# A change to a kernel

A Trainium2 kernel in raw Bass. Each change is traced through the code before it is run; then its result is given, and at the end why.

## The inputs

The reference program's inputs, by name, type and shape:

~~~text
x: float32 [512, 512]
src: int32 [8192]
dst: int32 [8192]
edge_attr_8: float32 [8192, 8]
L0_gnn_Wq: float32 [512, 512]
L0_gnn_bq: float32 [512]
L0_gnn_Wk: float32 [512, 512]
L0_gnn_bk: float32 [512]
L0_gnn_Wv: float32 [512, 512]
L0_gnn_bv: float32 [512]
L0_gnn_Wo: float32 [512, 512]
L0_gnn_bo: float32 [512]
L0_gnn_ln1_g: float32 [512]
L0_gnn_ln1_b: float32 [512]
L0_gnn_ln2_g: float32 [512]
L0_gnn_ln2_b: float32 [512]
L0_gnn_W1: float32 [512, 1024]
L0_gnn_b1: float32 [1024]
L0_gnn_W2: float32 [1024, 512]
L0_gnn_b2: float32 [512]
L1_gnn_W_l: float32 [512, 512]
L1_gnn_b_l: float32 [512]
L1_gnn_W_r: float32 [512, 512]
L1_gnn_gamma: float32 [512]
L1_gnn_beta: float32 [512]
L2_gnn_W1: float32 [512, 1024]
L2_gnn_b1: float32 [1024]
L2_gnn_W2: float32 [1024, 512]
L2_gnn_b2: float32 [512]
L3_gnn_eps: float32 []
L3_gnn_W1: float32 [512, 512]
L3_gnn_b1: float32 [512]
L3_gnn_W2: float32 [512, 512]
L3_gnn_b2: float32 [512]
L3_gnn_gamma: float32 [512]
L3_gnn_beta: float32 [512]
~~~

## The kernel

This version passes the check below. Parts that the changes do not touch are left out, as marked.

~~~python
from collections import namedtuple
from contextlib import ExitStack
import concourse.bass as bass
from concourse import mybir
ALU = mybir.AluOpType
ACT = mybir.ActivationFunctionType
AX = mybir.AxisListType
F32 = mybir.dt.float32
F32R = mybir.dt.float32r
BF16 = mybir.dt.bfloat16
F16 = mybir.dt.float16
I32 = mybir.dt.int32
U16 = mybir.dt.uint16
P = 128
N = 512
D = 512
F = 1024
H = 8
HP = H // 2
DH = D // H
E = 8192
NT = N // P
FT = F // P
ET = E // P
BW = 14
NBK = -(-N // BW)
KW = H + 1
BROWS = BW * KW
# ... lines 29 to 31 left out
assert NT * TAKEN + NT * LEFT == N and LEFT * NT <= BW and NBK == NT * BLOCKS + 1
SLOTS = 100
GROUP = 4
NG = SLOTS // GROUP
RING = 2
ACC = 4
STAGES = 3
# ... lines 39 to 44 stand in the diff
HIGHEST = 3e38
UNITS = NT * H // 2
HELD = 8
W_SHIFT = 60.0
TINY = 1e-37
COLS = {}
for _name, _tiles in (("bq", NT), ("bk", NT), ("ln1_g", NT), ("ln1_b", NT), ("ln2_g", NT), ("ln2_b", NT),
                      ("b1_0", FT), ("b_l", NT), ("gamma1", NT), ("beta1", NT), ("b1_2", FT), ("b1_3", NT)):
    COLS[_name] = (sum(t for _, t in COLS.values()), _tiles)
N_COLS = sum(t for _, t in COLS.values())
ROWS = ("bv", "bo", "b2_0", "b2_2", "b2_3", "gamma3", "beta3")
Place = namedtuple("Place", ("full", "rounded"))
def gnn_kernel(nc, x, src, dst, bias, eps, cols, rows, wq, wk, wv, wo, w1_0, w2_0,
               wl_t, wr_t, w1_2, w2_2, w1_3t, w2_3t, out):
    ctx = ExitStack()
    with ctx:
        def sb(name, shape, dt=F32):
            return ctx.enter_context(nc.sbuf_tensor(name, shape, dt))
        def sb_rounded(name, shape):
            at = nc.sbuf_base
            assert at % 32 == 0
# ... lines 66 to 76 left out
        k_t, k_t_r = sb_rounded("k_t", [P, NT, N])
        v_sb, v_sb_r = sb_rounded("v_sb", [P, NT, H, DH + 1])
        c1, c1_r = sb_rounded("c1", [P, NT, N])
        wide, wide_r = sb_rounded("wide", [P, FT, N])
        big, big_r = sb_rounded("big", [P, NT * KW, N])
# ... lines 82 to 86 left out
        iota_f = sb("iota_f", [P, N])
        ident_b = sb("ident_b", [P, P], BF16)
        before = sb("before", [P, P])
# ... lines 90 to 98 left out
        pairs_i = sb("pairs_i", [1, 1], I32)
        ends_u = sb("ends_u", [1, NBK + 3], U16)
        rows_u = sb("rows_u", [1, SLOTS], U16)
        rounds_i = sb("rounds_i", [1, 1], I32)
# ... lines 103 to 110 left out
        eps_c = sb("eps_c", [P, 1])
        gin_c = sb("gin_c", [P, 1])
        stats = sb("stats", [P, NT, 6])
        stats2 = sb("stats2", [P, NT, 2, 6])
        rcnt_c = sb("rcnt_c", [P, NT])
        mv = sb("mv", [P, NT, 2])
        std = sb("std", [P, NT])
# ... lines 118 to 123 stand in the diff
        steps = rcnt_sb[:, 0:1 + SLOTS]
        def both(view, full, rounded):
            return Place(view(full), view(rounded))
        late = row_bc[:, 1:, :].rearrange("p a n -> p (a n)")
        at, cuts = 0, {}
        for name, words in (("mask", SLOTS * BW), ("bias", HP * P), ("src", P), ("dst", P), ("low", P),
                            ("hot", SLOTS), ("pick", 2 * SLOTS), ("order", 2 * ET)):
# ... lines 131 to 140 left out
        idx_src = z_flat[0:ET, 0:P].bitcast(I32)
        idx_dst = z_flat[0:ET, P:2 * P].bitcast(I32)
# ... lines 143 to 149 left out
        wp = wslot_r[:, 3, :, :].rearrange("p t n -> p (t n)")[:, 0:SLOTS * 2 * KW].rearrange(
            "p (s a k) -> p s a k", a=2, k=KW)
        st_ring = c1_r[:, :, :].rearrange("p t n -> p (t n)")[:, 0:RING * GROUP * 2 * BROWS].rearrange(
            "p (g a w k) -> p g a w k", g=RING, w=BW, k=KW)
        hot_ring = wide_r[:, 0:RING * GROUP, :].rearrange("p (g s) n -> p g s n", g=RING)
        c2 = wslot[:, 0, :, :]
        by_head = big[:, :, :].rearrange("p (t k) n -> p t k n", k=KW)
        counts = by_head[:, :, H, :]
        warm = ident_b[:, :].unsqueeze(1).broadcast_to([P, N // P, P])
        no_edge = t_sb
        q_hi, q_lo, k_lo = x_sb_r, q_t_r, k_t_r
        k_hi = wslot_r[:, 0, :, :]
# ... lines 162 to 167 stand in the diff
        z_at = both(lambda a: a[:, :, :], z_sb, z_sb_r)
        t_at = both(lambda a: a[:, :, :], t_sb, t_sb_r)
        LAST_BANKS = (3, 0, 1, 2)
        FF1_BANKS = (6, 7, 4, 5, 0, 1, 2, 3)
        spare_at = both(lambda a: a[:, :, :, :].rearrange("p t h d -> p (t h d)")[:, 0:NT * D].rearrange(
            "p (t n) -> p t n", t=NT), v_sb, v_sb_r)
        t_lo = both(lambda a: a[:, 3, :, :], wslot, wslot_r)
        wide_at = both(lambda a: a[:, :, :], wide, wide_r)
        wide_lo = both(lambda a: a[:, 1:3, :, :].rearrange("p s t n -> p (s t) n"), wslot, wslot_r)
        c1_hi, c1_lo = both(lambda a: a[:, :, :], q_t, q_t_r), both(lambda a: a[:, :, :], k_t, k_t_r)
        c2_hi = t_lo
        c2_lo = both(lambda a: a[:, 0, :, :], wslot, wslot_r)
        def unit(n):
            return both(lambda a: a[:, n * FT:(n + 1) * FT, :], big, big_r)
        weights = {"w1_0": (unit(0), unit(1)), "w2_0": (unit(2), unit(3)), "w_lr": (unit(0), unit(1)),
                   "w1_2": (unit(2), unit(3)), "w2_2": (unit(0), unit(1)), "w_3": (unit(2), unit(3))}
        def colp(name, t):
            a, _ = COLS[name]
# ... lines 186 to 188 left out
        acc = ctx.enter_context(nc.psum_tensor("acc", [P, ACC * N], F32))
        bank = [acc[:, i * N:(i + 1) * N] for i in range(ACC)]
        bank += [ctx.enter_context(nc.psum_tensor(f"bank{i}", [P, N], F32)) for i in range(ACC, 8)]
        S = {name: sem(name) for name in (
# ... lines 193 to 197 left out
            "rcnt_ready", "dinv_ready", "c1_parts_ready", "loops_added", "c2_hi_ready", "mean_ready",
# ... lines 199 to 201 left out
            "x_sums", "z_scalar", "w_hi", "pick_zeros", "meets_ready", "ranks_mm", "ranks_ready", "ends_mm", "ends_ready", "rounds_ready", "slots_ready", "slots_mm",
            "picks_ready", "rows_ready", "picks_mm", "weights_mm", "weights_read", "round_steps", "built", "pair_mm", "pair_steps",
            "evacuated", "staged", "b_out0", "b_out1", "b_out2", "c2_in", "qkv_mm",
            "qkv_ready",
            "c1_ready", "no_edge_ready", "bv_in", "b_ready", "qk_steps", "st_mm", "lows_found", "e_ready", "e_turned",
            "p_ready", "pv_mm", "x_again", "att_ready", "wo_mm", "ff1_mm",
# ... lines 208 to 214 stand in the diff
                            ("gin_mid", NT)):
            hi_by, lo_by = "scalar", "vector"
            hi_by, lo_by = "hi_" + hi_by, "lo_" + lo_by
            parts[name] = (hi_by, made[hi_by], lo_by, made[lo_by])
            made[hi_by] += tiles
            made[lo_by] += tiles
        qkv_group = [g for g, steps in enumerate([7, 4, 3] + [2] * 13 + [0, 2, 0, 2, 0, 2, 0] + [2]) for _ in range(steps)]
        Z_BANKS = (3, 0, 4, 5)
        LAST_V = range(3 * NT - 2, 3 * NT)
        assert qkv_group[NT * LAST_V[0] - 1] + RING < NG - 1
# ... lines 225 to 235 left out
        def _(sp):
            for t in range(NT):
                sp.dma_start(x_sb[:, t, :], x[t * P:(t + 1) * P, :]).then_inc(S[f"x_in{t}"], 16)
            sp.dma_start(wslot[:, 0, :, :], k_major(wq)).then_inc(S["wq_in"], 16)
            sp.dma_start(wslot[:, 1, :, :], k_major(wk)).then_inc(S["wk_in"], 16)
            sp.dma_start(wslot[:, 2, :, :], k_major(wv)).then_inc(S["wv_in"], 16)
            sp.dma_start(row_bc[:, 0, :], rows[0:1, :].partition_broadcast(P)).then_inc(S["bv_in"], 16)
            for b in range(NBK):
                sp.wait_ge(S["staged"], b + 1)
                for (t, nodes), first, n in block_parts(b):
                    sp.dma_start(by_head[nodes, t, :, :],
                                 stage[first * KW:(first + n) * KW, b % STAGES, :]
                                 ).then_inc(S[f"b_out{b % STAGES}"], 16)
            for k in range(STAGES):
                sp.wait_ge(S[f"b_out{k}"], blocks_out(k, NBK))
            sp.sem_inc(S["b_ready"], 1)
            sp.wait_ge(S["weights_read"], 2)
            sp.dma_start(wslot[:, 3, :, :], k_major(wo)).then_inc(S["wo_in"], 16)
# ... lines 254 to 259 stand in the diff
                sp.dma_start(x_sb[:, t, :], x[t * P:(t + 1) * P, :]).then_inc(S["x_again"], 16)
            sp.wait_ge(S["c2_in"], 16)
            sp.wait_ge(S["pv_mm"], 2 * NT)
            def load(name, matrix, half=None):
                to = weights[name][0].full
                if half is not None:
                    to = to[:, half * NT:(half + 1) * NT, :]
                elif matrix.shape[1] == F:
                    to = to.rearrange("p (k a) n -> p k (a n)", a=2)
# ... lines 269 to 284 stand in the diff
            sp.wait_ge(S["out_done"], 16 * NT)
        @block.gpsimd
        def _(pool):
            nc.gpsimd.iota(steps[:, :], [[1, 1 + SLOTS]], base=0, channel_multiplier=0,
                           allow_small_or_imprecise_dtypes=True).then_inc(S["tables"], 1)
            nc.gpsimd.memset(ident[:, :], 0.0).then_inc(S["pool_order"], 1)
            nc.gpsimd.memset(ones[:, :], 1.0).then_inc(S["pool_order"], 1)
            pool.wait_ge(S["pool_order"], 2)
            nc.gpsimd.affine_select(out=ident[:, :], in_=ident[:, :], compare_op=ALU.not_equal, fill=1.0,
                                    base=0, pattern=[[-1, P]], channel_multiplier=1).then_inc(S["consts"], 1)
            nc.gpsimd.affine_select(out=before[:, :], in_=ones[:, :], compare_op=ALU.is_gt, fill=0.0,
                                    base=0, pattern=[[1, P]], channel_multiplier=-1).then_inc(S["consts"], 1)
            nc.gpsimd.iota(low_f, [[-BW, NBK + 1]], base=(NBK - 1) * BW, channel_multiplier=0,
# ... lines 298 to 303 stand in the diff
            pool.wait_ge(S["lows_ready"], 1)
            node_of = iota_f[:, :].rearrange("p (t c) -> p t c", t=NT)
            for t in range(NT):
                nc.gpsimd.iota(node_of[:, t, 0:TAKEN].rearrange("p (i j) -> p i j", j=BLOCKS),
                               [[1, BW], [BW, BLOCKS]], base=t * TAKEN, channel_multiplier=0,
                               allow_small_or_imprecise_dtypes=True).then_inc(S["tables"], 1)
            nc.gpsimd.iota(node_of[:, :, TAKEN:], [[LEFT, NT], [1, LEFT]], base=NT * TAKEN, channel_multiplier=0,
                           allow_small_or_imprecise_dtypes=True).then_inc(S["tables"], 1)
        @block.scalar
        def _(act):
# ... lines 314 to 323 left out
            def twice(name, t, whole, hi, source, function, done, between=None, **kw):
                nc.scalar.activation(hi.rounded[:, t, :], source, function, **kw).then_inc(S[parts[name][0]], 1)
                if between:
                    between()
                nc.scalar.activation(whole.full[:, t, :], source, function, **kw).then_inc(S[done], 1)
            def ln_relu_parts(n, name, whole, hi, done, ahead=False):
# ... lines 330 to 336 left out
            def ln_relu(n, to, done):
                for t in range(NT):
                    ln_std(n, t)
                    act.wait_ge(S["ln_coef"], n * NT + t + 1)
                    nc.scalar.activation(to[:, t, :], x_sb[:, t, :], ACT.Relu, bias=shift[:, t:t + 1],
                                         scale=rstd[:, t:t + 1]).then_inc(S[done], 1)
            def weight_hi(name, q):
                part = slice(q * FT // 4, (q + 1) * FT // 4)
                lo, hi = weights[name]
                nc.scalar.copy(hi.rounded[:, part, :], lo.full[:, part, :]).then_inc(S[name + "_hi"], 1)
            def to_t(done, banks, to=t_sb, gain=None, offset=None):
                for t in range(NT):
                    act.wait_ge(S["turned"], done + t + 1)
# ... lines 350 to 365 left out
            nc.scalar.activation(x_means[:, :], x_sums[:, :], ACT.Copy, scale=-1.0 / D).then_inc(S["x_sums"], 1)
            act.wait_ge(S["x_sums"], 3)
            for t in range(2):
                nc.scalar.activation(h_sb[:, t, :], x_sb[:, t, :], ACT.Square, bias=x_means[:, t:t + 1],
                                     accum_out=x_squares[:, t:t + 1]).then_inc(S["x_sums"], 1)
            nc.scalar.activation(mv[:, 0:2, 0], x_means[:, :], ACT.Copy, scale=-1.0).then_inc(S["ln_var"], 1)
            act.wait_ge(S["x_sums"], 5)
            nc.scalar.activation(mv[:, 0:2, 1], x_squares[:, :], ACT.Copy, scale=1.0 / D).then_inc(S["ln_var"], 1)
# ... lines 374 to 386 left out
            for q in range(2):
                from_pe = bank[6 + q][:, 0:4 * SLOTS].rearrange("p (h s) -> p s h", h=4)
                nc.scalar.copy(wp[:, 0:SLOTS, 0, 4 * q:4 * q + 4], from_pe).then_inc(S["w_hi"], 1)
# ... lines 390 to 399 left out
            def clear(b):
                nc.scalar.copy(bank[b][0:BROWS, :], zero_c[0:BROWS, :].broadcast_to([BROWS, N])
# ... lines 402 to 410 left out
            for b in range(NBK):
                if b % 8 == 0:
                    _, pairs_end = nc.values_load_multi_w_load_instructions(
# ... lines 414 to 417 left out
                    act.wait_ge(S[f"b_out{b % STAGES}"], blocks_out(b % STAGES, b))
                nc.scalar.copy(stage[0:BROWS, b % STAGES, :], a).then_inc(S["staged"], 1)
                act.wait_ge(S["staged"], b + 1)
                if b >= NBK - ACC:
                    act.sem_inc(S["evacuated"], 1)
                else:
                    nc.scalar.copy(a, zero_c[0:BROWS, :].broadcast_to([BROWS, N])).then_inc(S["evacuated"], 1)
# ... lines 425 to 431 stand in the diff
            for n in range(UNITS):
                if n == 1:
                    counts_out(2)
                    counts_out(3)
                for a in range(2):
                    i, h = 2 * n + a, 2 * (n % 4) + a
# ... lines 438 to 441 left out
            def hi_part(name, t, hi, source, function=ACT.Copy, **kw):
                nc.scalar.activation(hi.rounded[:, t, :], source, function, **kw).then_inc(S[parts[name][0]], 1)
            act.wait_ge(S["wo_in"], 16)
            for t in range(NT):
                nc.scalar.copy(c1_hi.rounded[:, t, :], t_lo.full[:, t, :]).then_inc(S["wo_hi"], 1)
# ... lines 447 to 518 left out
            for t in range(NT):
                act.wait_ge(S["gin1_mm"], t + 1)
# ... lines 521 to 524 left out
        def _(dve):
            order = [0]
            def link(ins):
                order[0] += 1
                ins.then_inc(S["vector_order"], 1)
                dve.wait_ge(S["vector_order"], order[0])
# ... lines 531 to 535 left out
            def split_lo(name, t, whole, hi, lo=None, ready=None):
                hi_by, before_hi, lo_by, _ = parts[name]
                dve.wait_ge(S[hi_by], before_hi + t + 1)
                if ready:
                    dve.wait_ge(S[ready[0]], ready[1] + t + 1)
                to = whole if lo is None else lo
                nc.vector.tensor_tensor(to.rounded[:, t, :], whole.full[:, t, :], hi.rounded[:, t, :].bitcast(F32),
                                        ALU.subtract).then_inc(S[lo_by], 1)
            def rest_of(name, t, source, hi, lo, scale=None):
                hi_by, before_hi, lo_by, _ = parts[name]
                dve.wait_ge(S[hi_by], before_hi + t + 1)
                if scale is None:
                    ins = nc.vector.tensor_tensor(lo.rounded[:, t, :], source, hi.rounded[:, t, :].bitcast(F32),
                                                  ALU.subtract)
                else:
                    ins = nc.vector.scalar_tensor_tensor(out=lo.rounded[:, t, :], in0=source, scalar=scale,
# ... lines 552 to 554 left out
            def weight_hi(name, q):
                part = slice(q * FT // 4, (q + 1) * FT // 4)
                lo, hi = weights[name]
                nc.vector.tensor_copy(hi.rounded[:, part, :], lo.full[:, part, :]).then_inc(S[name + "_hi"], 1)
            def weight_lo(name, q, after):
                part = slice(q * FT // 4, (q + 1) * FT // 4)
                lo, hi = weights[name]
# ... lines 562 to 564 left out
            def moments(t, source, done):
                link(nc.vector.bn_stats(stats[:, t, :], source[:, t, :]))
                nc.vector.bn_aggr(mv[:, t, :], stats[:, t, :]).then_inc(S[done], 1)
            def ln_coef(n, t, divided=False):
# ... lines 569 to 573 left out
                nc.vector.scalar_tensor_tensor(out=shift[:, c], in0=mv[:, t, 0:1], scalar=-1.0, in1=rstd[:, c],
                                               op0=ALU.mult, op1=ALU.mult).then_inc(S["ln_coef"], 1)
            def ln_plain(n, t, source):
                dve.wait_ge(S["ln_coef"], n * NT + t + 1)
                nc.vector.tensor_scalar(z_sb[:, t, :], source[:, t, :], rstd[:, t:t + 1], shift[:, t:t + 1],
                                        ALU.mult, ALU.add).then_inc(S["z_ready"], 1)
# ... lines 580 to 592 left out
            nc.vector.scalar_tensor_tensor(out=meets, in0=high_f, scalar=tops[:, 1:2], in1=meets_lo,
                                           op0=ALU.is_ge, op1=ALU.mult).then_inc(S["meets_ready"], 1)
# ... lines 595 to 599 left out
            nc.vector.tensor_scalar(low_b, bank[5][0:NBK, 0:P], -1.0, 1.0, ALU.mult, ALU.add).then_inc(S["lows_ready"], 1)
# ... lines 601 to 603 left out
            def ln_coefs(n):
                dve.wait_ge(S["ln_std"], n * NT + NT)
                link(nc.vector.reciprocal(rstd[:, :], std[:, :]))
                nc.vector.scalar_tensor_tensor(out=shift[:, :], in0=mv[:, :, 0], scalar=-1.0, in1=rstd[:, :],
                                               op0=ALU.mult, op1=ALU.mult).then_inc(S["ln_coef"], NT)
# ... lines 609 to 636 left out
            def slot_picks(r, base, c):
# ... lines 638 to 640 left out
                for a in range(2):
                    half = slice(a * ET, (a + 1) * ET)
                    last = nc.vector.tensor_tensor(pick2[half, a, c], bank[4][half, column(PICK)], slot1[half, c],
                                                   ALU.is_equal)
                last.then_inc(S["picks_ready"], 1)
                nc.vector.tensor_single_scalar(rows_u[:, c], bank[4][0:1, column(NEEDS)], float(NBK + 1),
                                               ALU.add).then_inc(S["rows_ready"], 1)
# ... lines 648 to 677 left out
            def left_sides(u, s0):
                c = slice(s0, s0 + GROUP)
                nc.vector.tensor_tensor(
# ... lines 681 to 683 left out
                    wp[:, c, :, :].bitcast(F32).rearrange("p s a k -> p (s a) k").unsqueeze(2).broadcast_to(
                        [P, 2 * GROUP, BW, KW]), ALU.mult).then_inc(S["built"], 1)
# ... lines 686 to 688 left out
            def qkv_out(n):
                t = n % NT
                dve.wait_ge(S["qkv_mm"], n + 1)
                if n < 2 * NT:
                    b = colp("bq" if n < NT else "bk", t)
                    hi, lo = (q_hi, q_lo) if n < NT else (k_hi, k_lo)
                    nc.vector.tensor_scalar(hi[:, t, :], bank[4 + t][:, :], b, None, ALU.add).then_inc(S["qk_steps"], 1)
                    dve.wait_ge(S["qk_steps"], n + 1)
                    ins = nc.vector.scalar_tensor_tensor(out=lo[:, t, :], in0=bank[4 + t][:, :], scalar=b,
                                                         in1=hi[:, t, :].bitcast(F32), op0=ALU.add,
                                                         op1=ALU.subtract)
                else:
                    ins = nc.vector.tensor_tensor(v_sb[:, t, :, 0:DH],
# ... lines 702 to 764 left out
            def edges_out(m):
                source = bank[4][:, :] if m == 0 else c1[:, m, :]
                dve.wait_ge(*((S["c2_turned"], 1) if m == 0 else (S["c1_ready"], 2 if m == 1 else m + 1)))
                nc.vector.tensor_scalar(no_edge[:, m, :], source, 0.0, NO_EDGE, ALU.is_equal, ALU.mult
                                        ).then_inc(S["no_edge_ready"], 1)
            def lowest(n):
# ... lines 771 to 773 left out
                for a in range(2):
# ... lines 775 to 777 left out
                    nc.vector.tensor_tensor_reduce(
                        out=held_e[:, i % HELD, :], in0=bank[2 * (n % 2) + a][:, :], in1=no_edge[:, m, :],
                        scale=-DH ** -0.5, scalar=HIGHEST, op0=ALU.add, op1=ALU.min,
                        accum_out=low_col[:, m, h:h + 1]).then_inc(S["lows_found"], 1)
# ... lines 782 to 789 left out
            def normalise(j):
# ... lines 791 to 795 left out
                nc.vector.tensor_tensor(z_sb[:, m, half * (D // 2):(half + 1) * (D // 2)].rearrange(
                                            "p (h d) -> p h d", h=NT), o[:, :, 0:DH],
                                        rsum[:, half, :].unsqueeze(2).broadcast_to([P, NT, DH]), ALU.mult
                                        ).then_inc(S["att_ready"], 1)
            def on_diagonal(to, column):
                nc.vector.tensor_tensor(to.rearrange("p (t c) -> p t c", t=NT),
                                        ident[:, :].unsqueeze(1).broadcast_to([P, NT, P]),
                                        column[:, :].unsqueeze(2).broadcast_to([P, NT, P]), ALU.mult
                                        ).then_inc(S["deg_diag"], 1)
            def wo_lo(t):
                dve.wait_ge(S["wo_hi"], t + 1)
                nc.vector.tensor_tensor(t_lo.rounded[:, t, :], t_lo.full[:, t, :],
                                        c1_hi.rounded[:, t, :].bitcast(F32), ALU.subtract).then_inc(S["wo_lo"], 1)
# ... lines 809 to 811 left out
            for n in range(UNITS):
# ... lines 813 to 818 left out
                    normalise(n // 2 - 1)
                if n in (5, 7, 9, 11):
                    t = n // 2 - 2
                    nc.vector.tensor_reduce(deg[:, t:t + 1], counts[:, t, :], AX.X, ALU.add
                                            ).then_inc(S["deg_parts"], 1)
                if n == 13:
                    dve.wait_ge(S["deg_parts"], NT)
# ... lines 826 to 831 stand in the diff
                    mark(nc.vector.tensor_tensor(h_sb[:, n // 2 - 3, :], h_sb[:, n // 2 - 3, :], rowp("bo"), ALU.add))
            settle()
            for t in range(NT - 1):
                wo_lo(t)
            normalise(UNITS // 2 - 1)
            wo_lo(NT - 1)
            for t in range(NT):
                rest_of("att", t, bank[t][:, :], t_at, c1_lo)
            dve.wait_ge(S["deg_std"], 1)
            link(nc.vector.reciprocal(dinv_c[:, :], dinv_c[:, :]))
            on_diagonal(dinv_bc, dinv_c)
            for t in range(NT + 1):
                if t < NT:
                    dve.wait_ge(S["wo_mm"], t + 1)
                    link(nc.vector.tensor_tensor(h_sb[:, t, :], bank[4 + t][:, :], h_sb[:, t, :], ALU.add))
# ... lines 847 to 855 left out
            for t in range(NT):
                split_lo("ff_in", t, t_lo, t_at, ready=("t_ready", NT))
# ... lines 858 to 871 left out
            for t in range(NT):
                link(nc.vector.tensor_copy(c1_hi.rounded[:, t, :], c1[:, t, :]))
                nc.vector.tensor_tensor(c1_lo.rounded[:, t, :], c1[:, t, :], c1_hi.rounded[:, t, :].bitcast(F32),
                                        ALU.subtract).then_inc(S["c1_parts_ready"], 1)
# ... lines 876 to 890 left out
            for t in range(NT):
                dve.wait_ge(S["agg1_mm"], t + 1)
# ... lines 893 to 904 left out
            for t in range(NT):
                d = slice(t * P, (t + 1) * P)
                nc.vector.tensor_tensor(c1_lo.rounded[:, t, d], c1[:, t, d], c1_hi.rounded[:, t, d].bitcast(F32),
                                        ALU.subtract).then_inc(S["loops_added"], 1)
# ... lines 909 to 967 left out
            for t in range(NT):
                dve.wait_ge(S["agg2_mm"], t + 1)
# ... lines 970 to 988 left out
            for t in range(NT):
                nc.vector.tensor_copy(c2_hi.rounded[:, t, :], c2[:, t, :]).then_inc(S["c2_hi_ready"], 1)
# ... lines 991 to 1000 left out
            for t in range(NT + 1):
                if t < NT:
                    dve.wait_ge(S["agg2b_mm"], t + 1)
# ... lines 1004 to 1018 left out
            nc.vector.tensor_copy(b2_rows[0], rowp("b2_3")[0:1, :]).then_inc(S["b2_rows"], 1)
            nc.vector.tensor_copy(one_row, ones[0:1, :]).then_inc(S["b2_rows"], 1)
            dve.wait_ge(S["b2_rows"], 2)
            nc.vector.tensor_tensor(b2_rows[1], rowp("b2_3")[0:1, :], b2_rows[0].bitcast(F32), ALU.subtract
                                    ).then_inc(S["b2_rows"], 1)
            for t in range(NT):
                split_lo("gin_mid", t, wide_lo, wide_at, ready=("gin1_ready", 0))
            for t in range(NT):
                c = slice(t, t + 1)
                dve.wait_ge(S["gin2_mm"], t + 1)
                link(nc.vector.bn_stats(stats[:, t, :], bank[t][:, :]))
                nc.vector.bn_aggr(mv[:, t, :], stats[:, t, :]).then_inc(S["ln_var"], 1)
                dve.wait_ge(S["ln_var"], 6 * NT + t + 1)
                mark(nc.vector.scalar_tensor_tensor(out=z_sb[:, t, :], in0=bank[t][:, :], scalar=mv[:, t, 0:1],
                                                    in1=rowp("gamma3"), op0=ALU.subtract, op1=ALU.mult))
                dve.wait_ge(S["ln_std"], 6 * NT + t + 1)
                link(nc.vector.reciprocal(rstd[:, c], std[:, c]))
                nc.vector.scalar_tensor_tensor(out=z_sb[:, t, :], in0=z_sb[:, t, :], scalar=rstd[:, c],
                                               in1=x_sb[:, t, :], op0=ALU.mult, op1=ALU.add
                                               ).then_inc(S["out_ready"], 1)
        @block.tensor
        def _(pe):
            def tile(ap, t):
                return ap[:, t * P:(t + 1) * P]
            def turn(source, first, done):
                for c in range(NT):
                    for t in range(NT):
                        last = nc.tensor.transpose(tile(bank[first + c], t), tile(source[:, t, :], c), ident[:, :])
                    last.then_inc(S[done], 1)
            def turn_by_row(source, first, ready, base, done, between=None):
                for t in range(NT):
                    if between and t == NT // 2:
                        between()
                    pe.wait_ge(S[ready], base + t + 1)
                    for c in range(NT):
                        last = nc.tensor.transpose(tile(bank[first + c], t), tile(source[:, t, :], c), ident[:, :])
                        if t == NT - 1:
                            last.then_inc(S[done], 1)
            def halves(hi, lo, n=NT):
                return [(hi.rounded[:, k, :], lo.rounded[:, k, :]) for k in range(n)]
# ... lines 1059 to 1069 stand in the diff
                    for n, (a, r) in enumerate(terms):
# ... lines 1071 to 1080 stand in the diff
                        pe.wait_ge(*second)
                    for k, (a, r) in enumerate(terms):
                        if ready and m == 0:
                            pe.wait_ge(*ready[k][0])
                        nc.tensor.matmul(bank[banks[m]][:, :], tile(a[0], m), r[0], start=(k == 0 and not started),
                                         stop=False)
                for k, (a, r) in enumerate(terms if by_tile else ()):
                    pe.wait_ge(*ready[k][0])
                    for m in range(by_tile):
                        if k == 0 and m in free:
                            pe.wait_ge(*free[m])
                        nc.tensor.matmul(bank[banks[m]][:, :], tile(a[0], m), r[0], start=(k == 0), stop=False)
                for m in range(by_tile, group):
                    highs(m)
                for m, b in enumerate(banks):
                    if m >= group:
                        highs(m)
                    if m == 0 and weight_lo:
                        pe.wait_ge(S[weight_lo], 4)
                    for k, (a, r) in enumerate(terms):
# ... lines 1101 to 1108 stand in the diff
                    nc.tensor.matmul(bank[b][:, :].rearrange("p (a n) -> p a n", a=N // P), ident_b[:, :], warm, start=True, stop=True)
            def weight(name, n=FT):
                pe.wait_ge(S[name + "_hi"], 4)
                lo, hi = weights[name]
                if n == NT:
                    lo, hi = (Place(*(v.rearrange("p (k a) n -> p k (a n)", a=2) for v in a)) for a in (lo, hi))
                return halves(hi, lo, n)
            def product(banks, lhs, rhs, done, ready=None, base=0):
                for m, b in enumerate(banks):
                    for k, (a, r) in enumerate(zip(lhs, rhs)):
                        if ready and m == 0:
                            pe.wait_ge(S[ready], base + k + 1)
                        last = nc.tensor.matmul(bank[b][:, :], tile(a, m), r, start=(k == 0),
                                                stop=(k == len(lhs) - 1))
                    last.then_inc(S[done], 1)
            def ks(a, n=NT):
                return [a[:, k, :] for k in range(n)]
            lo, hi = (0, 1, 2, 3), (4, 5, 6, 7)
# ... lines 1127 to 1143 left out
            def bias_spread():
                pe.wait_ge(S["bias_column"], 1)
                for a in range(2):
                    last = nc.tensor.matmul(bank[6][a * ET:(a + 1) * ET, P:P + HP],
                                            top_c[:, a:a + 1].broadcast_to([HP, ET]), ident[0:HP, 0:HP],
                                            start=True, stop=True)
                last.then_inc(S["bias_spread"], 1)
            def pair_table(r, c):
# ... lines 1152 to 1167 left out
                for h in range(HP):
                    if type(r) is int:
                        to = bank[6 + h // 2][:, h % 2 * 2 * SLOTS:(h % 2 + 1) * 2 * SLOTS].rearrange(
                            "p (a s) -> p a s", a=2)[:, :, c]
                    else:
                        to = chunk_w[:, h * 2 * GROUP:(h + 1) * 2 * GROUP].rearrange("p (a s) -> p a s", a=2)
                        nc.tensor.matmul(bank[4][:, P:].rearrange("p (a n) -> p a n", n=P), ident_b[:, :],
                                         warm[:, 1:, :], start=True, stop=True)
                    last = nc.tensor.matmul(to, att_b[:, h, :], pick2[:, :, c], start=True, stop=True)
                last.then_inc(S["weights_mm"], 1)
# ... lines 1178 to 1180 left out
            def qkv_step(n):
                to, left, right, k = qkv[n]
# ... lines 1183 to 1189 left out
            def choices(s0, n=GROUP):
                _, held = nc.values_load_multi_w_load_instructions(
# ... lines 1192 to 1194 left out
            def pairs(g, u, held):
                pe.wait_ge(S["built"], g + 1)
                for k in range(GROUP):
                    pe.wait_ge(S["evacuated"], held[k])
                    to = acc[0:BROWS, bass.ds((held[k] & (ACC - 1)) * N, N)]
                    for a in range(2):
                        last = nc.tensor.matmul(to, st_ring[:, u, 2 * k + a, :, :].rearrange("p w k -> p (w k)"),
                                                hot_ring[:, u, k, :], start=False, stop=False, skip_group_check=True)
                    last.then_inc(S["pair_mm"], 1)
            def zeros(banks):
                for b in banks:
                    last = nc.tensor.matmul(bank[b].rearrange("p (a n) -> p a n", n=P),
# ... lines 1207 to 1218 left out
            for i, t in enumerate((0, 2, 1, 3)):
                pe.wait_ge(*((S["z_ready"], t + 1) if t < 2 else (S["z_scalar"], t - 1)))
                for c in range(NT):
                    last = nc.tensor.transpose(tile(bank[Z_BANKS[c]], t), tile(z_sb[:, t, :], c), ident[:, :])
                    if i == NT - 1:
                        last.then_inc(S["turned"], 1)
# ... lines 1225 to 1244 left out
            def scores(n):
# ... lines 1246 to 1248 left out
                for i, (left, right) in enumerate(((q_hi, k_hi), (q_hi, k_lo), (q_lo, k_hi))):
                    for a in range(2):
                        r = slice(a * DH, (a + 1) * DH)
                        last = nc.tensor.matmul(bank[2 * (n % 2) + a][:, :], left[r, k, m * P:(m + 1) * P],
                                                right[r, k, :], start=(i == 0), stop=(i == 2))
                last.then_inc(S["st_mm"], 1)
            def e_turn(n):
                for a in range(2):
                    i = 2 * n + a
                    pe.wait_ge(S["e_ready"], i + 1)
                    if i == 0:
                        pe.wait_ge(S["c1_ready"], 2)
                    if i >= 2:
                        pe.wait_ge(S["p_ready"], i - 1)
                    for t in range(NT):
                        last = nc.tensor.transpose(tile(bank[4 + a], t), tile(held_e[:, i % HELD, :], t), ident[:, :])
                    last.then_inc(S["e_turned"], 1)
            def weighted(n):
                m, half = n // 4, n % 4 // 2
                pe.wait_ge(S["p_ready"], 2 * n + 2)
                if n == 0:
                    pe.wait_ge(S["c1_ready"], NT)
                if n >= 4 and n % 2 == 0:
                    pe.wait_ge(S["att_ready"], n // 2 - 1)
                for a in range(2):
                    h = 2 * (n % 4) + a
                    o = bank[6 + half][:, (h % 4) * (DH + 1):(h % 4 + 1) * (DH + 1)]
                    for t in range(NT):
                        last = nc.tensor.matmul(o, by_head[:, t, h, m * P:(m + 1) * P], v_sb[:, t, h, :],
                                                start=(t == 0), stop=(t == NT - 1))
                if n % 2 == 1:
                    last.then_inc(S["pv_mm"], 1)
            pe.wait_ge(S["staged"], NBK)
            def counts_turn(c):
                for t in range(NT):
                    last = nc.tensor.transpose(tile(bank[4 + c], t), tile(counts[:, t, :], c), ident[:, :])
                last.then_inc(S["c2_turned"], 1)
# ... lines 1286 to 1303 left out
            for t in range(NT):
                pe.wait_ge(S["att_ready"], 2 * NT - 1 if t == NT - 1 else 2 * t + 2)
                for c in range(NT):
                    if t == NT - 1 and c == NT // 2:
                        pe.wait_ge(S["att_ready"], 2 * NT)
                    last = nc.tensor.transpose(tile(bank[c], t), tile(z_sb[:, t, :], c), ident[:, :])
                    if t == NT - 1:
                        last.then_inc(S["turned"], 1)
# ... lines 1312 to 1314 left out
            product_in_parts(hi, halves(t_at, c1_lo), halves(c1_hi, t_lo), reads("att"), "wo_mm", group=2)
# ... lines 1316 to 1321 left out
            product_in_parts(FF1_BANKS, weight("w1_0", NT), halves(t_at, t_lo), reads("ff_in"), "ff1_mm",
                             group=FT, weight_lo="w1_0_lo", second=(S["t_ready"], 2 * NT), by_tile=NT,
                             free={2: (S["rcnt_ready"], 1), 3: (S["dinv_ready"], 1)})
            pe.wait_ge(S["ff1_ready"], NT)
            product_in_parts(hi, halves(wide_at, wide_lo, FT), weight("w2_0"), reads("ff_mid", FT), "ff2_mm",
                             weight_lo="w2_0_lo")
            pe.wait_ge(S["c1_parts_ready"], NT)
# ... lines 1329 to 1347 stand in the diff
            def lin_part(m, left, right, ready, first, done=None):
                to = bank[4 + m][:, :]
                for k in range(NT):
                    if ready:
                        pe.wait_ge(*ready[k][0])
                    nc.tensor.matmul(to, tile(left[k][0], m), right[k][0], start=(first and k == 0), stop=False)
                for k in range(NT):
                    if ready:
                        pe.wait_ge(*ready[k][1])
                    nc.tensor.matmul(to, tile(left[k][0], m), right[k][1], start=False, stop=False)
                    last = nc.tensor.matmul(to, tile(left[k][1], m), right[k][0], start=False,
                                            stop=(not first and k == NT - 1))
                if done:
                    last.then_inc(S[done], 1)
            def back(t):
                pe.wait_ge(S["bn_ready"], t + 1)
                for c in range(NT):
                    if t == c == NT - 1:
                        pe.wait_ge(S["third_added"], 1)
                    to = tile(bank[t], c) if t < NT - 1 else bank[LAST_BANKS[c]][:, 0:P]
                    last = nc.tensor.transpose(to, tile(bn_t[:, t, :], c), ident[:, :])
                    if t == NT - 1 or c == NT - 1:
                        last.then_inc(S["back_mm"], 1)
            pe.wait_ge(S["w_lr_lo"], 2)
            pe.wait_ge(*reads("h1_t")[NT - 1][1])
            for m in range(NT):
                lin_part(m, w_lr[NT:], h1_t, None, True)
            pe.wait_ge(S["w_lr_lo"], 4)
            for m in range(NT):
                lin_part(m, w_lr[:NT], mean, reads("mean") if m == 0 else None, False, "lin1_mm")
                if m >= 1:
                    back(m - 1)
# ... lines 1380 to 1392 stand in the diff
            product_in_parts(hi, w_3[:NT], halves(spare_at, z_at), reads("gin_in"), "gin1_mm",
                             group=NT, weight_lo="w_3_lo", by_tile=NT)
            pe.wait_ge(S["b2_rows"], 3)
            for b in lo:
                nc.tensor.matmul(bank[b][:, :], one_row, b2_rows[0], start=True, stop=False)
                nc.tensor.matmul(bank[b][:, :], one_row, b2_rows[1], start=False, stop=False)
            product_in_parts(lo, halves(wide_at, wide_lo), w_3[NT:], reads("gin_mid"), "gin2_mm", started=True)
def kernel(**inputs):
# ... lines 1401 to 1407 left out
    node_at = np.concatenate([taken, np.arange(NT * TAKEN, N).reshape(NT, LEFT)], axis=1).reshape(N)
# ... lines 1409 to 1432 left out
~~~

## The check

Each version is built for the chip and then run in the instruction-level simulator with its race detector on. The run must end, and the outputs must be finite and agree with the reference within bounds. A version can fail by a data race, a semaphore race, a deadlock, NaN or inf, wrong values, a read of memory that it has not written, or a refusal by the build. The simulator fills memory that was never written with NaN and refuses most reads of bytes that still belong to an earlier tile.

## Change 1, to the kernel above

~~~diff
--- before.py
+++ after.py
@@ -39,6 +39,9 @@
 FIXED = SLOTS - GROUP
 MAX_TRIPS = -(-(ET * NBK - FIXED) // GROUP)
 FLOOR = -3e38
+KEYS = 1024
+EXACT = 4096
+assert E < 2 * EXACT + 1 and N <= KEYS and E * KEYS + N < 2 ** 24
 ENDS, PICK, NEEDS = 130, 200, 400
 LN_EPS = 1e-5
 NO_EDGE = -1e30
@@ -118,6 +121,12 @@
         rstd = sb("rstd", [P, NT])
         shift = sb("shift", [P, NT])
         bn_mean = sb("bn_mean", [P, NT])
+        out_deg = sb("out_deg", [P, NT])
+        row_key = sb("row_key", [P, NT])
+        top_keys = sb("top_keys", [1, 8])
+        top_i = sb("top_i", [1, 2], I32)
+        top_tiles = sb("top_tiles", [1, 2], I32)
+        same_tile = sb("same_tile", [1, 1], I32)
         rsum = sb("rsum", [P, NT, 4])
         dinv_c = sb("dinv_c", [P, NT])
         rcnt_sb = sb("rcnt_sb", [P, N])
@@ -162,6 +171,9 @@
         held_e = wide
         rcnt_bc, dinv_bc = rcnt_sb[:, :], iota_f[:, :]
         bn_t = wide[:, NT:, :]
+        key_row = iota_f[0:1, :]
+        star_hi = both(lambda a: a[:, NT * KW - 4:NT * KW - 2, :], big, big_r)
+        star_c = both(lambda a: a[:, NT * KW - 2:NT * KW, :], big, big_r)
         b2_rows = [k_t_r[0:1, 0, :], k_t_r[0:1, 1, :]]
         one_row = k_t_r[0:1, 2, 0:P]
         h_at = both(lambda a: a[:, :, :], h_sb, h_sb_r)
@@ -208,7 +220,8 @@
             "ff1_ready", "ff2_mm", "deg_mm", "deg_diag", "deg_parts", "deg_std", "third_added", "loop_steps", "c2_turned", "c2_ready",
             "agg1_mm", "lin1_mm", "bn_var", "bn_std", "bn_coef", "bn_ready", "back_mm", "y_ready",
             "agg2_mm", "agg2_ready", "gcn1_mm", "gcn1_ready", "gcn2_mm", "gcn2_ready", "agg2b_mm", "agg3_mm",
-            "agg3_ready", "gin1_mm", "gin1_ready", "gin2_mm", "b2_rows", "out_ready")}
+            "agg3_ready", "key_base", "out_degs", "keys_ready", "keys_row", "tops_ready", "c_star_in", "h1_star_in", "y_star_in",
+            "loops_star_in", "gcn_star_in", "gin1_mm", "gin1_ready", "gin2_mm", "b2_rows", "out_ready")}
         parts, made = {}, {"hi_scalar": 0, "lo_vector": 0}
         for name, tiles in (("att", NT), ("ff_in", NT), ("ff_mid", FT), ("h1", NT), ("h1_t", NT), ("mean", NT), ("y", NT),
                             ("gcn_in", NT), ("gcn_mid", FT), ("gcn_out", NT), ("h3", NT), ("gin_in", NT),
@@ -254,6 +267,8 @@
             for n in range(1, len(ROWS)):
                 sp.dma_start(row_bc[:, n, :], rows[n:n + 1, :].partition_broadcast(P)
                              ).then_inc(S["rows_in"], 16)
+            sp.wait_ge(S["keys_ready"], 1)
+            sp.dma_start(key_row.rearrange("a (p t) -> a p t", t=NT), row_key[:, :]).then_inc(S["keys_row"], 16)
             sp.wait_ge(S["st_mm"], UNITS)
             sp.dma_start(c2, counts).then_inc(S["c2_in"], 16)
             for t in range(NT):
@@ -269,16 +284,36 @@
                 sp.dma_start(to, k_major(matrix)).then_inc(S[name + "_in"], 16)
             load("w1_0", w1_0)
             load("w2_0", w2_0)
+            sp.wait_ge(S["tops_ready"], 1)
+            tops_at = [sp.value_load(top_tiles[0:1, j:j + 1], min_val=0, max_val=NT - 1) for j in range(2)]
+            def star(to, j, source, done):
+                sp.dma_start(to.full[:, j:j + 1, :], source.full[:, bass.ds(tops_at[j], 1), :]).then_inc(S[done], 16)
+            def all_hi(name):
+                hi_by, before_hi, _, _ = parts[name]
+                sp.wait_ge(S[hi_by], before_hi + NT)
             sp.wait_ge(S["ff1_mm"], FT)
             load("w_lr", wl_t, 0)
             load("w_lr", wr_t, 1)
             sp.wait_ge(S["ff2_mm"], NT)
             load("w1_2", w1_2)
+            sp.wait_ge(S["c1_parts_ready"], NT)
+            star(star_c, 0, c1_lo, "c_star_in")
+            all_hi("h1")
+            star(star_hi, 0, z_at, "h1_star_in")
             sp.wait_ge(S["lin1_mm"], NT)
             load("w2_2", w2_2)
+            sp.wait_ge(S["loops_added"], NT)
+            for j in range(2):
+                star(star_c, j, c1_lo, "loops_star_in")
+            all_hi("y")
+            for j in range(2):
+                star(star_hi, j, spare_at, "y_star_in")
             sp.wait_ge(S["gcn1_mm"], FT)
             load("w_3", w1_3t, 0)
             load("w_3", w2_3t, 1)
+            all_hi("gcn_out")
+            for j in range(2):
+                star(star_hi, j, spare_at, "gcn_star_in")
             for t in range(NT):
                 sp.wait_ge(S["out_ready"], t + 1)
                 sp.dma_start(out[t * P:(t + 1) * P, :], z_sb[:, t, :]).then_inc(S["out_done"], 16)
@@ -298,6 +333,8 @@
                            allow_small_or_imprecise_dtypes=True).then_inc(S["tables"], 2)
             nc.gpsimd.iota(need_c[:, :], [[0, 1]], base=-NBK, channel_multiplier=1,
                            allow_small_or_imprecise_dtypes=True).then_inc(S["tables"], 1)
+            nc.gpsimd.iota(row_key[:, :], [[P, NT]], base=0, channel_multiplier=1,
+                           allow_small_or_imprecise_dtypes=True).then_inc(S["key_base"], 1)
             nc.gpsimd.memset(pick, 0.0).then_inc(S["pick_zeros"], 1)
             nc.gpsimd.memset(wp[:, :, 0, H:].bitcast(F32), 1.0).then_inc(S["tables"], 1)
             nc.gpsimd.memset(wp[:, :, 1, H:].bitcast(F32), 0.0).then_inc(S["tables"], 1)
@@ -425,7 +462,8 @@
             nc.scalar.activation(std[:, 0:1], zero_c[:, :], ACT.Exp).then_inc(S["scalar_order"], 1)
             def counts_out(t):
                 act.wait_ge(S["c2_turned"], t + 1)
-                nc.scalar.copy(c1[:, t, :], bank[4 + t][:, :]).then_inc(S["c1_ready"], 1)
+                nc.scalar.activation(c1[:, t, :], bank[4 + t][:, :], ACT.Copy, accum_out=out_deg[:, t:t + 1]
+                                     ).then_inc(S["c1_ready"], 1)
             counts_out(1)
             act.wait_ge(S["no_edge_ready"], 1)
             counts_out(0)
@@ -826,6 +864,22 @@
                     link(nc.vector.tensor_single_scalar(rcnt_c[:, :], deg[:, :], 1.0, ALU.max))
                     link(nc.vector.reciprocal(rcnt_c[:, :], rcnt_c[:, :]))
                     on_diagonal(rcnt_bc, rcnt_c)
+                if n == 3:
+                    dve.wait_ge(S["c1_ready"], NT)
+                    dve.wait_ge(S["key_base"], 1)
+                    nc.vector.scalar_tensor_tensor(out=row_key[:, :], in0=out_deg[:, :], scalar=float(KEYS),
+                                                   in1=row_key[:, :], op0=ALU.mult, op1=ALU.add
+                                                   ).then_inc(S["keys_ready"], 1)
+                if n == 10:
+                    dve.wait_ge(S["keys_row"], 16)
+                    link(nc.vector.max(top_keys[:, :], key_row))
+                    link(nc.vector.tensor_copy(top_i[:, :], top_keys[:, 0:2]))
+                    link(nc.vector.tensor_scalar(top_tiles[:, :], top_i[:, :], P.bit_length() - 1, NT - 1,
+                                                 ALU.logical_shift_right, ALU.bitwise_and))
+                    link(nc.vector.tensor_tensor(same_tile[:, :], top_tiles[:, 0:1], top_tiles[:, 1:2],
+                                                 ALU.is_equal))
+                    nc.vector.tensor_tensor(top_tiles[:, 1:2], top_tiles[:, 1:2], same_tile[:, :],
+                                            ALU.bitwise_xor).then_inc(S["tops_ready"], 1)
                 if n == 4:
                     dve.wait_ge(S["rows_in"], 16 * (len(ROWS) - 1))
                 if n in (6, 8, 10, 12):
@@ -1059,11 +1113,19 @@
             def reads(name, n=NT):
                 hi_by, before_hi, lo_by, before_lo = parts[name]
                 return [((S[hi_by], before_hi + k + 1), (S[lo_by], before_lo + k + 1)) for k in range(n)]
-            def product_by_row(banks, lhs, rhs, ready, done):
+            def starred(to, m, left, right, n, done):
+                for j in range(n):
+                    if m == 0:
+                        for ready in done:
+                            pe.wait_ge(S[ready], 16 * (j + 1))
+                    last = nc.tensor.matmul(to, tile(left.rounded[:, j, :], m), right.rounded[:, j, :], start=False,
+                                            stop=(j == n - 1))
+                return last
+            def product_by_row(banks, lhs, rhs, ready, done, star=None):
                 terms = list(zip(lhs, rhs))
                 for n, (a, r) in enumerate(terms):
                     pe.wait_ge(*ready[n][0])
-                    for i in range(2):
+                    for i in range(1 if star else 2):
                         for m, b in enumerate(banks):
                             nc.tensor.matmul(bank[b][:, :], tile(a[0], m), r[i], start=(n == 0 and i == 0), stop=False)
                 for m, b in enumerate(banks):
@@ -1071,10 +1133,12 @@
                         if m == 0:
                             pe.wait_ge(*ready[n][1])
                         last = nc.tensor.matmul(bank[b][:, :], tile(a[1], m), r[0], start=False,
-                                                stop=(n == len(terms) - 1))
+                                                stop=(not star and n == len(terms) - 1))
+                    if star:
+                        last = starred(bank[b][:, :], m, star_hi, star_c, 2, star)
                     last.then_inc(S[done], 1)
             def product_in_parts(banks, lhs, rhs, ready, done, group=1, weight_lo=None, second=None, started=False,
-                                 by_tile=0, free={}):
+                                 by_tile=0, free={}, star=None):
                 terms = list(zip(lhs, rhs))
                 def highs(m):
                     if second and m == NT:
@@ -1101,8 +1165,11 @@
                         if ready and m == 0:
                             pe.wait_ge(*ready[k][1])
                         nc.tensor.matmul(bank[b][:, :], tile(a[0], m), r[1], start=False, stop=False)
-                        last = nc.tensor.matmul(bank[b][:, :], tile(a[1], m), r[0], start=False,
-                                                stop=(k == len(terms) - 1))
+                        if not star:
+                            last = nc.tensor.matmul(bank[b][:, :], tile(a[1], m), r[0], start=False,
+                                                    stop=(k == len(terms) - 1))
+                    if star:
+                        last = starred(bank[b][:, :], m, star_c, star_hi, 2, star)
                     last.then_inc(S[done], 1)
             def keep_warm(b, n):
                 for _ in range(n):
@@ -1329,19 +1396,16 @@
             h1, c1s = halves(z_at, spare_at), halves(c1_hi, c1_lo)
             for k in range(NT):
                 pe.wait_ge(*reads("h1")[k][0])
-                for i in range(2):
-                    for m in range(NT):
-                        nc.tensor.matmul(bank[m][:, :], tile(h1[k][0], m), c1s[k][i], start=(k == 0 and i == 0),
-                                         stop=False)
+                for m in range(NT):
+                    nc.tensor.matmul(bank[m][:, :], tile(h1[k][0], m), c1s[k][0], start=(k == 0), stop=False)
             pe.wait_ge(S["h_ready"], 2 * NT)
             turn(h_sb, 4, "turned")
             for k in range(NT):
                 pe.wait_ge(*reads("h1")[k][1])
                 for m in range(NT):
-                    last = nc.tensor.matmul(bank[m][:, :], tile(h1[k][1], m), c1s[k][0], start=False,
-                                            stop=(k == NT - 1))
-                    if k == NT - 1:
-                        last.then_inc(S["agg1_mm"], 1)
+                    nc.tensor.matmul(bank[m][:, :], tile(h1[k][1], m), c1s[k][0], start=False, stop=False)
+            for m in range(NT):
+                starred(bank[m][:, :], m, star_hi, star_c, 1, ("c_star_in", "h1_star_in")).then_inc(S["agg1_mm"], 1)
             lo_w, hi_w = weights["w_lr"]
             w_lr = halves(hi_w, lo_w, FT)
             h1_t, mean = halves(t_at, t_lo), halves(wide_at, wide_lo)
@@ -1380,13 +1444,15 @@
             back(NT - 1)
             keep_warm(4, 12)
             pe.wait_ge(S["loops_added"], NT)
-            product_by_row(hi, halves(spare_at, z_at), halves(c1_hi, c1_lo), reads("y"), "agg2_mm")
+            product_by_row(hi, halves(spare_at, z_at), halves(c1_hi, c1_lo), reads("y"), "agg2_mm",
+                           star=("loops_star_in", "y_star_in"))
             product_in_parts(lo + hi, weight("w1_2", NT), halves(t_at, t_lo), reads("gcn_in"), "gcn1_mm",
                              group=NT, weight_lo="w1_2_lo", by_tile=NT)
             pe.wait_ge(S["gcn1_ready"], NT)
             product_in_parts(lo, halves(wide_at, wide_lo, FT), weight("w2_2"), reads("gcn_mid", FT), "gcn2_mm",
                              weight_lo="w2_2_lo")
-            product_in_parts(hi, halves(c1_hi, c1_lo), halves(spare_at, z_at), reads("gcn_out"), "agg2b_mm")
+            product_in_parts(hi, halves(c1_hi, c1_lo), halves(spare_at, z_at), reads("gcn_out"), "agg2b_mm",
+                             star=("gcn_star_in",))
             pe.wait_ge(S["c2_ready"], NT)
             product_by_row(lo, halves(t_at, h_at), halves(c2_hi, c2_lo), reads("h3"), "agg3_mm")
             w_3 = weight("w_3")
~~~

### Trace

**Step 1. Inventory, in the diff's order.**
- Constants `KEYS = 1024` and `EXACT = 4096`, with an assert.
- New SBUF: `out_deg`, `row_key` `[P, NT]`; `top_keys` `[1, 8]`; `top_i`, `top_tiles` `[1, 2]`; `same_tile` `[1, 1]`.
- Views: `key_row` is row 0 of `iota_f`; `star_hi` is `big` 32..33; `star_c` is `big` 34..35.
- Ten new semaphores.
- SP: the key DMA, a wait on `tops_ready`, two register loads, and star DMAs in three phases.
- Pool: an iota into `row_key`.
- ACT: `counts_out` gains `accum_out`.
- DVE: key arithmetic at n == 3 and the top two tiles at n == 10.
- PE: `starred`; a `star` argument in both product helpers; agg1, agg2 and agg2b drop the `c1_lo` term for all tiles except the starred ones.

**Step 2. Is the arithmetic sound?** A key is deg*1024 + t*128 + p. Its largest value is 8192*1024 + 511 = 8389119, below 2^24, so fp32 holds it exactly. `P.bit_length() - 1` is 7, and shifting then masking with 3 gives t. With equal tiles, XOR with 1 gives another tile; otherwise XOR with 0 keeps it. Both indices lie in 0..3.

Two entries above 4096 in separate rows would need 8194 edges, so one star serves agg1. With loops added, two entries of 4096 can become 4097, and two stars serve. The design takes integers up to 4096 as exact in float32r; the Trainium skill does not say. Ordinary small counts leave nothing in `c1_lo` either way.

**Step 3. Key path ordering.** Pool's iota increments `key_base`, and DVE waits for it and for `c1_ready` NT. The in-place `scalar_tensor_tensor` increments `keys_ready`; SP waits for 1 and copies `row_key` into `key_row`. DVE waits for `keys_row` 16 before `max`. Every later short operation is linked, and the last one increments `tops_ready`. The `[P, NT]` source and `[1, 128, 4]` destination both hold 512 elements; the printed `stage` DMA also pairs differing shapes. `dinv_bc` overwrites `iota_f` on DVE after `max`. Any reads of `iota_f` in left-out lines cannot be checked.

**Step 4. Can the new waits form a cycle?** SP waits on `keys_ready` after the row loads, and DVE reaches that point at n == 3. It needs `c1_ready` 4, from ACT's `counts_out(2)` and `counts_out(3)` at n == 1. The PE order for those turns is partly left out. `weighted(0)` already waits for `c1_ready` NT, and nothing printed makes ACT's n == 1 need DVE past n == 3. `tops_ready` comes at n == 10 and does not need the `w_lr` loads behind SP's wait. `all_hi("h1")`, `all_hi("y")` and `all_hi("gcn_out")` each sit behind the weights those phases need. No cycle appears.

**Step 5. Does the star storage overlap anything live?** `unit(3)` ends at 31, and `big` has 36 rows, so 32..35 lie beyond the weights. They are t = 3, k = 5..8 of `by_head`: heads 5 to 7 and the counts. SP has waited for `pv_mm` 2*NT and `c2_in` 16. DVE's reads of counts precede `c1_parts_ready`, which SP also waits for. The first overwrite is ordered.

**Step 6. Are star slots reused safely?** `star_c` slot 0 is written for agg1 and rewritten after `lin1_mm` NT. PE matmuls complete in order and lin1 follows agg1, so those reads have ended. `star_hi` is rewritten for gcn_out after `gcn1_mm` FT, which follows agg2. `star_c` stays for agg2b, which need not wait for it again.

Sources: DVE rewrites `c1_lo` diagonals after waiting for `agg1_mm`, and PE waits for `c_star_in` 16 before its first increment. `z_at` is covered by `h1_star_in` in the same way.

**Step 7. Operand forms.** DMA writes `to.full`, while PE reads `left.rounded`, the same bytes under the float32r name. Writing the rounded name from SP would be a cast, which SP's DMA does not do, so the full name suits the DMA. The bytes copied were already rounded by `hi.rounded` or `c1_lo.rounded` writes. Whether the build demands a rounding producer for a float32r read is not settled by the lines shown. The start flags remain on k == 0, and the stop moves to the starred matmul.

**Step 8. What does each starred wait prove?** In agg1, n is 1. `c_star_in` and `h1_star_in` each receive one DMA, and PE waits for 16, so the full count proves the landing.

In agg2, SP runs:
`for j in range(2): star(star_c, j, c1_lo, "loops_star_in")`
and, after `all_hi("y")`:
`for j in range(2): star(star_hi, j, spare_at, "y_star_in")`.
Nothing stands between j = 0 and j = 1. Both DMAs are in flight on one semaphore, 16 each. PE, for m == 0, executes `pe.wait_ge(S[ready], 16 * (j + 1))`: at j = 0 it waits for 16, then reads `star_hi[:, 0]` and `star_c[:, 0]`; at j = 1 it waits for 32.

Can 16 arrive without DMA 0? The Trainium skill's DMA page says a DMA's 16 counts come from engines that finish independently, completion is not FIFO per issuing engine, and two in-flight DMAs sharing a semaphore let a wait pass on the later one's counts. So 15 counts of DMA 0 plus one of DMA 1, or all 16 of DMA 1, meet the j = 0 wait.

**Step 9. Does another line close it?** The `reads("y")` waits concern the source parts, not the copies. `loops_star_in` may in practice be at 32 early, but no wait demands it before the j = 0 matmul. `y_star_in` follows immediately after the hi parts. PE's later wait for 32 comes after the first read. `gcn_star_in` repeats the shape in agg2b. By contrast, the printed passing code gives input tiles `x_in{t}` and stages `b_out{...}` their own semaphores, and collects `out_done` and `rows_in` at their full totals. Nothing closes the question.

**Step 10. Weighing.** Arithmetic, reuse, storage and the wait graph hold on the printed lines. The intermediate wait of 16 on `loops_star_in`, then on `y_star_in` and `gcn_star_in`, can be met by different increments. Stale star data is the consequence, but the ambiguous wait is met first. The values would probably still agree, since lo counts are zero on ordinary inputs, so the detector is what would object. The residual doubts are the float32r producer rule and whether the detector treats one queue's DMAs as ordered. The forecast is a semaphore race in agg2.

Verdict before the run: it fails with a semaphore race (chance of passing: 27 in 100).

### Result

The version read memory that it had not written, or went out of bounds.

~~~text
RuntimeError: Attempt to read data for sbuf tensor k_t (id: 17) accessed memory that's potentially conflicting with
  - k_t_rounded_54 (line 69, 
~~~

## Trying a fix

The message, cut after "(line 69,", refuses a read of `k_t` whose bytes were written as `k_t_rounded_54`. The first `star` call copies `c1_lo`; its line reads `source.full`, thus `k_t`, but the DVE wrote those tiles through `c1_lo.rounded`. `z_at` and `spare_at` parts are likewise written rounded and read full. The destination has the mirror slip: `to.full` is written and `starred` reads `left.rounded` and `right.rounded`. A repair must name the rounded tensors on both sides while keeping float32 on both, since SP cannot cast; `bitcast(F32)` does this, as in `split_lo`. The `star` helper covers every call. Step 8's fault is also real: the wait for 16 can be met by either of two unordered DMAs, so `starred` must await the full `16 * n`.

~~~diff
--- before.py
+++ after.py
@@ -288,5 +288,6 @@
             tops_at = [sp.value_load(top_tiles[0:1, j:j + 1], min_val=0, max_val=NT - 1) for j in range(2)]
             def star(to, j, source, done):
-                sp.dma_start(to.full[:, j:j + 1, :], source.full[:, bass.ds(tops_at[j], 1), :]).then_inc(S[done], 16)
+                sp.dma_start(to.rounded[:, j:j + 1, :].bitcast(F32),
+                             source.rounded.bitcast(F32)[:, bass.ds(tops_at[j], 1), :]).then_inc(S[done], 16)
             def all_hi(name):
                 hi_by, before_hi, _, _ = parts[name]
@@ -1118,5 +1119,5 @@
                     if m == 0:
                         for ready in done:
-                            pe.wait_ge(S[ready], 16 * (j + 1))
+                            pe.wait_ge(S[ready], 16 * n)
                     last = nc.tensor.matmul(to, tile(left.rounded[:, j, :], m), right.rounded[:, j, :], start=False,
                                             stop=(j == n - 1))
~~~

Both ends of each star copy now carry the name under which the bytes are written and later read, and both are float32, so SP moves them without a cast. Each starred product waits for 16 or 32, the full total, so no partial count decides anything. The main risk is a build rule that a float32r matmul operand must come from a rounding writer, which a float32 DMA into the rounded tensor may break. Left-out readers of `iota_f` are a smaller one. Passing is somewhat likelier than not. Chance of passing: 60 in 100.

The patched version passed the check.

The run bears out the two hunks together: the build accepts float32 DMAs into the rounded tensor, and neither the read nor a race is reported; the patched version was not run on a chip. The name hunk moves the same bytes and satisfies the simulator's tracking. The wait hunk cures the ordering fault and gives up only the overlap of slot 0's product with slot 1's copy. Neither hunk was run alone. The calls that write the parts in `z_at` and `spare_at` are left out; that those are written under the rounded name rests on the printed helpers `twice` and `hi_part`, which write `hi.rounded`.

## Why change 1 failed

The rule for names comes from the message: of two tensors over one address, a read such as this DMA's must go through the one that last wrote the bytes. Before change 1, no printed line had a DMA read these parts. The address and bits are the same under either name, so for this fault only the checker objects.

The semaphore has its own rule: with two DMAs in flight on it, an increment that a wait does not count must be ordered after that wait or after the counted increments. The second DMA's were ordered after neither.

The trace in hindsight. Step 7 went wrong. It observed that "DMA writes `to.full`, while PE reads `left.rounded`, the same bytes under the float32r name" and took the full name as suitable. It noted that the source was written through `hi.rounded` or `c1_lo.rounded`, but did not ask what that means for a read through `source.full`. Its remark that writing the rounded name from SP would be a cast holds for the bare float32r name; with `.bitcast(F32)` on both sides there is no cast. Its open doubt, whether the build demands a rounding producer, is answered for these lines: the patched version builds and passes with float32 DMAs into the rounded tensor.

Steps 8 and 9 found a second fault, the wait `16 * (j + 1)` with two DMAs in flight on one semaphore. By the Trainium skill's DMA page that wait could pass on a chip before slot 0 had landed. The failing run did not get as far as showing it, because the name fault came first: the first star DMA belongs to agg1, before agg2. Whether the detector would have reported it is therefore not shown. The forecast in step 10 was therefore wrong about which fault would be met first.

To carry over. When a new DMA or read uses one of two tensor names laid over the same bytes, check under which name those bytes were last written, and use that name with a bitcast if the dtype must differ. Write a copy's destination under the name that its readers use.
